# A change to a kernel

A Trainium2 kernel in Tile. Each change is traced through the code before it is run; then its result is given, and at the end why.

## The inputs

From the reference program:

~~~python
kernel_name = 'mk_conv_seq_d2_conv_nchw512_da11cf'
def setup_inputs(seed: int = 0):
    np.random.seed(seed)
    _w = jnp.asarray
    def _rec_inputs():
        import jax
        import jax.numpy as jnp
        _gk = jax.random.key(seed)
        x = -0.0002928 + 1 * jax.random.normal(jax.random.fold_in(_gk, 1), (8, 512, 32, 32), jnp.float32)
        return x
    x = _rec_inputs()
    def _L0_conv_setup():
        import jax, jax.numpy as jnp
        import numpy as np
        import math
        C = 512
        NUM_HEADS = 8
        HEAD_DIM = C // NUM_HEADS
        GROUPS = 8
        EPS = 1e-05
        key = jax.random.key(seed)
        ks = jax.random.split(key, 7)
        B, H, W = (8, 32, 32)
        x = jax.random.normal(ks[0], (B, C, H, W), dtype=jnp.float32)
        gn_scale = jax.random.normal(ks[1], (C,), dtype=jnp.float32) * 0.02 + 1.0
        gn_bias = jax.random.normal(ks[2], (C,), dtype=jnp.float32) * 0.02
        qkv_w = jax.random.normal(ks[3], (3 * C, C), dtype=jnp.float32) / math.sqrt(C)
        qkv_b = jax.random.normal(ks[4], (3 * C,), dtype=jnp.float32) * 0.02
        proj_w = jax.random.normal(ks[5], (C, C), dtype=jnp.float32) / math.sqrt(C)
        proj_b = jax.random.normal(ks[6], (C,), dtype=jnp.float32) * 0.02
        return {'x': x, 'gn_scale': gn_scale, 'gn_bias': gn_bias, 'qkv_w': qkv_w, 'qkv_b': qkv_b, 'proj_w': proj_w, 'proj_b': proj_b}
    _L0_conv_all = _L0_conv_setup()
    _L0_conv_in = {k: v for k, v in _L0_conv_all.items() if k in ('gn_scale', 'gn_bias', 'qkv_w', 'qkv_b', 'proj_w', 'proj_b', )}
    del _L0_conv_all
    def _L1_conv_setup():
        import jax, jax.numpy as jnp
        import numpy as np
        NUM_HEADS = 8
        NUM_GROUPS = 32
        EPS = 1e-05
        key = jax.random.key(seed)
        ks = jax.random.split(key, 7)
        B, C, H, W = (8, 512, 32, 32)
        x = jax.random.normal(ks[0], (B, C, H, W), dtype=jnp.float32)
        gn_w = jnp.ones((C,), dtype=jnp.float32)
        gn_b = jnp.zeros((C,), dtype=jnp.float32)
        qkv_w = jax.random.normal(ks[1], (3 * C, C), dtype=jnp.float32) * (1.0 / np.sqrt(C))
        qkv_b = jnp.zeros((3 * C,), dtype=jnp.float32)
        proj_w = jax.random.normal(ks[2], (C, C), dtype=jnp.float32) * (1.0 / np.sqrt(C))
        proj_b = jnp.zeros((C,), dtype=jnp.float32)
        return {'x': x, 'gn_w': gn_w, 'gn_b': gn_b, 'qkv_w': qkv_w, 'qkv_b': qkv_b, 'proj_w': proj_w, 'proj_b': proj_b}
    _L1_conv_all = _L1_conv_setup()
    _L1_conv_in = {k: v for k, v in _L1_conv_all.items() if k in ('gn_w', 'gn_b', 'qkv_w', 'qkv_b', 'proj_w', 'proj_b', )}
    del _L1_conv_all
    return {
        "x": x,
        "L0_conv_gn_scale": _L0_conv_in["gn_scale"],
        "L0_conv_gn_bias": _L0_conv_in["gn_bias"],
        "L0_conv_qkv_w": _L0_conv_in["qkv_w"],
        "L0_conv_qkv_b": _L0_conv_in["qkv_b"],
        "L0_conv_proj_w": _L0_conv_in["proj_w"],
        "L0_conv_proj_b": _L0_conv_in["proj_b"],
        "L1_conv_gn_w": _L1_conv_in["gn_w"],
        "L1_conv_gn_b": _L1_conv_in["gn_b"],
        "L1_conv_qkv_w": _L1_conv_in["qkv_w"],
        "L1_conv_qkv_b": _L1_conv_in["qkv_b"],
        "L1_conv_proj_w": _L1_conv_in["proj_w"],
        "L1_conv_proj_b": _L1_conv_in["proj_b"],
    }
~~~

## The kernel

This version passes the check below. Parts that the changes do not touch are left out, as marked.

~~~python
import math
from collections import deque
from contextlib import ExitStack
from functools import partial
import concourse.bass as bass
import concourse.tile as tile
from concourse import mybir
from concourse.bass import ts
from concourse.masks import make_identity
F32 = mybir.dt.float32
I32 = mybir.dt.int32
AF = mybir.ActivationFunctionType
ALU = mybir.AluOpType
AX = mybir.AxisListType
DEP = mybir.DependencyInfo(mybir.DependencyClass.Sync, mybir.DependencyReason.DATA)
P = 128
HEADS = 8
EPS = 1e-5
GROUPS = (8, 32)
GAMMA, BETA, QB, KB, VB, PB = range(6)
SUM_MIN, SUM_MAX = 2.0**-20, 2.0**60
def name_of(i):
    return getattr(i, "ins", i).name
def fast_path(ctx, tc, x, qkv_wT, proj_wT, vecs, groups, out, flag):
    nc = tc.nc
    B, C, N = x.shape
    CC = C // P
    D = C // HEADS
    NT = N // P
    FD = 512
    NH = N // FD
    H = P // 2
    FD2 = FD // 2
    BL = 32
    SCALE = 1.0 / math.sqrt(D)
    assert D == H and C == FD
    def pool(name, bufs, **kw):
        return ctx.enter_context(tc.tile_pool(name=name, bufs=bufs, **kw))
    const = pool("const", 1)
    wpool = pool("wpool", 1)
    xnpool = pool("xnpool", 1)
    aopool = pool("aopool", CC)
    vpool = pool("vpool", 1)
    qkpool = pool("qkpool", CC)
    ppool = pool("ppool", 4)
    accpool = pool("accpool", 2)
    tpool = pool("tpool", 1)
    tmppool = pool("tmppool", 2)
    trpool = pool("trpool", 2)
    rbpool = pool("rbpool", 2)
    small = pool("small", 2)
    ps = pool("ps", 1, space=bass.MemoryType.PSUM)
    dram = pool("dram", 2, space=bass.MemoryType.DRAM)
    mids = pool("mids", 1, space=bass.MemoryType.DRAM)
    sbank = [ps.tile([P, 2, FD], F32, tag=f"s{i}", name=f"s{i}") for i in range(2)]
    apair = [ps.tile([P, 2, FD], F32, tag=f"a{i}", name=f"a{i}") for i in range(2)]
    abank = [apair[i // 2][:, i % 2, :] for i in range(4)]
    turns = [t[:, i, :] for i in range(2) for t in (*sbank, *apair)]
    vec = const.tile([P, 2, 6, CC], F32, name="vec")
    gmat = const.tile([P, 2, P], F32, name="gmat")
    ones = const.tile([P, H], F32, name="ones")
    half = const.tile([P, CC], F32, name="half")
    okay = const.tile([P, 2 * BL], F32, name="okay")
    asum = const.tile([P, 2 * B * CC], F32, name="asum")
    mid = [mids.tile([C, N], F32, tag=f"mid{b}", name=f"mid{b}") for b in range(B)]
    units = [(l, b) for l in range(2) for b in range(B)]
    def gate(*insts):
        n = nc.tensor.nop(nofuse=True)
        n = getattr(n, "ins", n)
        for i in insts:
            tc.add_manual_dep(n, name_of(i), DEP, reason="tiles of the PE run independently")
    def load_x(u, tiles):
        l, b = units[u]
        src = x[b] if l == 0 else mid[b]
        for c in range(CC):
            nc.sync.dma_start(tiles[c], src[c * P : (c + 1) * P, :])
    def load_xn(u):
        t = xnpool.tile([P, CC, N], F32, tag="xn", name=f"xn_{u}")
        load_x(u, [t[:, c, :] for c in range(CC)])
        return t
    def load_res(u):
        tiles = [ppool.tile([P, N], F32, tag="p", name=f"x_{u}_{c}") for c in range(CC)]
        load_x(u, tiles)
        return tiles
    def load_weights(l):
        mats = []
        src = qkv_wT[l].rearrange("(c p) o -> p c o", p=P)
        for i in range(3):
            a = wpool.tile([P, CC, C], F32, tag=f"w{i}", name=f"w{i}_{l}")
            nc.sync.dma_start(a, src[:, :, i * C : (i + 1) * C])
            mats.append(a)
        return mats
    def mix_weights(l, mats, engine):
        lefts, parts = [], []
        add, sub = engine.tensor_add, engine.tensor_sub
        for i, a in enumerate(mats):
            a11, a12 = a[:, :2, :FD2], a[:, 2:, :FD2]
            a21, a22 = a[:, :2, FD2:], a[:, 2:, FD2:]
            s1, s2, s4 = (
                wpool.tile([P, 2, FD2], F32, tag=f"s{k}w{i}", name=f"s{k}w{i}_{l}")
                for k in (1, 2, 4)
            )
            parts += [
                partial(add, s1, a21, a22), partial(sub, s2, s1, a11),
                partial(sub, a21, a11, a21), partial(sub, s4, a12, s2),
            ]
            lefts.append({1: a11, 2: a12, 3: s4, 4: a22, 5: s1, 6: s2, 7: a21})
        return lefts, parts
    def mix_x(u, xn):
        b11, b12 = xn[:, :2, :FD], xn[:, :2, FD:]
        b21, b22 = xn[:, 2:, :FD], xn[:, 2:, FD:]
        t1, t2, t4 = (
            tpool.tile([P, 2, FD], F32, tag=f"t{k}", name=f"t{k}_{u}") for k in (1, 2, 4)
        )
        sub = nc.vector.tensor_sub
        parts = (
            lambda: sub(t1, b12, b11), lambda: sub(t2, b22, t1),
            lambda: sub(t4, b21, t2), lambda: sub(b12, b22, b12),
        )
        return {1: b11, 2: b21, 3: b22, 4: t4, 5: t1, 6: t2, 7: b12}, parts
    def load_proj(l):
        w = wpool.tile([P, CC, C], F32, tag="wproj", name=f"wproj_{l}")
        nc.sync.dma_start(w, proj_wT[l].rearrange("(c p) o -> p c o", p=P))
        return w
    def norm_parts(u, xs):
        l, _ = units[u]
        st = {}
        def work(name):
            return small.tile([P, CC], F32, tag=name, name=f"{name}_{u}")
        def stats(c, h):
            if c == 0 and h == 0:
                st["stats"] = small.tile([P, CC, NH, 6], F32, tag="stats", name=f"stats_{u}")
                st["mv"] = small.tile([P, CC, 2], F32, tag="mv", name=f"mv_{u}")
            nc.vector.bn_stats(st["stats"][:, c, h, :], xs[:, c, ts(h, FD)])
        def aggregate():
            for c in range(CC):
                st["last"] = nc.vector.bn_aggr(
                    st["mv"][:, c, :], st["stats"][:, c, :, :].rearrange("p h s -> p (h s)")
                )
        def grouped(bank, rhs, *after):
            gate(*after)
            for r in range(2):
                rows = slice(r * H, (r + 1) * H)
                nc.tensor.matmul(
                    bank[rows, :CC], gmat[rows, l, rows], rhs[rows], start=True, stop=True
                )
        def means(bank, *after):
            grouped(bank, st["mv"][:, :, 0], st["last"], *after)
            mean = st["mean"] = work("mean")
            nc.vector.tensor_copy(mean, bank[:, :CC])
            d = work("d")
            nc.vector.tensor_sub(d, st["mv"][:, :, 0], mean)
            d2 = work("d2")
            nc.vector.tensor_mul(d2, d, d)
            e = st["e"] = work("e")
            st["last"] = nc.vector.tensor_add(e, d2, st["mv"][:, :, 1])
        def variances(bank, *after):
            grouped(bank, st["e"], st["last"], *after)
            var = st["var"] = work("var")
            st["last"] = nc.vector.tensor_scalar_add(var, bank[:, :CC], EPS)
            y = st["y"] = work("y")
            nc.gpsimd.tensor_tensor(y, var, half, ALU.pow)
        def scales():
            y, var = st["y"], st["var"]
            y2 = work("y2")
            nc.vector.tensor_mul(y2, y, y)
            w = work("w")
            nc.vector.tensor_mul(w, y2, var)
            h = work("h")
            nc.vector.tensor_scalar(h, w, -0.5, 1.5, ALU.mult, ALU.add)
            rstd = work("rstd")
            nc.vector.tensor_mul(rstd, y, h)
            st["scale"] = work("scale")
            nc.vector.tensor_mul(st["scale"], rstd, vec[:, l, GAMMA, :])
            ms = work("ms")
            nc.vector.tensor_mul(ms, st["mean"], st["scale"])
            st["shift"] = work("shift")
            nc.vector.tensor_sub(st["shift"], vec[:, l, BETA, :], ms)
        def apply(c, h):
            cols = xs[:, c, ts(h, FD)]
            nc.scalar.activation(
                cols, cols, AF.Identity,
                bias=st["shift"][:, c : c + 1], scale=st["scale"][:, c : c + 1],
            )
        def apply_now(c):
            nc.vector.tensor_scalar(
                xs[:, c, :], xs[:, c, :], st["scale"][:, c : c + 1], st["shift"][:, c : c + 1],
                ALU.mult, ALU.add,
            )
        return st, stats, aggregate, means, variances, scales, apply, apply_now
    def norm_now(u, xs, between):
        _, stats, aggregate, means, variances, scales, apply, apply_now = norm_parts(u, xs)
        for c in range(CC):
            for h in range(NH):
                stats(c, h)
        aggregate()
        means(abank[0])
        variances(abank[2])
        for part in between:
            part()
        scales()
        for c in range(2):
            apply_now(c)
        for c in range(2, CC):
            for h in range(NH):
                apply(c, h)
    class Unit:
        pass
    def blocks(name, left, right, tokens, c11, others, done):
        bx, by, bz = apair[0], sbank[0], sbank[1]
        def products(bank, k, start, stop):
            a, b = left[k], right[k]
            for i in range(4 if tokens else 2):
                if tokens:
                    dst = bank[:, i // 2, (i % 2) * FD2 : (i % 2 + 1) * FD2]
                else:
                    dst = bank[:, i, :]
                for c in range(2):
                    at, moving = (b, a) if tokens else (a, b)
                    nc.tensor.matmul(
                        dst, at[:, c, ts(i, P)], moving[:, c, :],
                        start=start and c == 0 and not (tokens and i % 2),
                        stop=stop and c == 1, skip_group_check=True,
                    )
            done()
        def work(pool, tag, k):
            return pool.tile([P, 2, FD], F32, tag=tag, name=f"{k}_{name}")
        products(bx, 1, True, False)
        p1 = work(accpool, "acc", "p1")
        nc.scalar.copy(p1, bx)
        products(by, 6, True, False)
        u2 = work(trpool, "tr", "u2")
        nc.vector.tensor_add(u2, by, p1)
        products(bx, 2, False, True)
        c11(bx)
        products(by, 7, False, False)
        u3 = work(ppool, "p", "u3")
        nc.vector.tensor_add(u3, by, p1)
        products(bz, 5, True, False)
        others(1, 1, bz, u3)
        products(by, 4, False, True)
        others(1, 0, by, p1)
        products(bz, 3, False, True)
        others(0, 1, bz, u2)
    def projections(w, rest):
        u = w.u
        l, _ = units[u]
        w.last = {"q": [], "k": [], "v": []}
        g = 0
        def done():
            nonlocal g
            g += 1
            for part in rest.get(g, ()):
                part()
        for sel, bias in (("q", QB), ("k", KB)):
            tiles = [
                qkpool.tile([P, N], F32, tag=sel, name=f"{sel}_{u}_{pr}") for pr in range(CC)
            ]
            def c11(bank):
                for i in range(2):
                    w.last[sel].append(
                        nc.scalar.activation(
                            tiles[i][:, :FD], bank[:, i, :], AF.Identity,
                            bias=vec[:, l, bias, i : i + 1],
                        )
                    )
            def others(r, h, bank, more):
                for i in range(2):
                    pr = 2 * r + i
                    w.last[sel].append(
                        nc.vector.scalar_tensor_tensor(
                            tiles[pr][:, ts(h, FD)], bank[:, i, :], vec[:, l, bias, pr : pr + 1],
                            more[:, i, :], ALU.add, ALU.add,
                        )
                    )
            left = w.lefts["qk".index(sel)]
            blocks(f"{sel}_{u}", left, w.right, False, c11, others, done)
            setattr(w, sel, tiles)
        w.v = vpool.tile([P, NT, C], F32, tag="v", name=f"v_{u}")
        def of_tokens(t):
            return t.rearrange("p a (b o) -> p (a b) o", b=2)
        def v11(bank):
            w.last["v"].append(nc.scalar.copy(w.v[:, : NT // 2, :FD2], of_tokens(bank)))
        def v_others(r, h, bank, more):
            w.last["v"].append(
                nc.vector.tensor_add(
                    w.v[:, ts(h, NT // 2), ts(r, FD2)], of_tokens(bank), of_tokens(more)
                )
            )
        blocks(f"v_{u}", w.lefts[2], w.right, True, v11, v_others, done)
    def project(w, after):
        l, b = units[w.u]
        dst = mid[b] if l == 0 else out[b]
        g = 0
        for o in range(CC):
            for h in range(NH):
                bank = turns[2 + g % 2 + 4 * (g // 2 % 2)]
                for c in range(CC):
                    nc.tensor.matmul(
                        bank,
                        w.wproj[:, c, ts(o, P)],
                        w.ao[c][:, ts(h, FD)],
                        start=(c == 0),
                        stop=(c == CC - 1),
                    )
                cols = w.res[o][:, ts(h, FD)]
                w.evac = nc.vector.scalar_tensor_tensor(
                    cols, bank, vec[:, l, PB, o : o + 1], cols, ALU.add, ALU.add
                )
                after(g)
                g += 1
            nc.sync.dma_start(dst[o * P : (o + 1) * P, :], w.res[o])
    def project_last(w, rest):
        l, b = units[w.u]
        dst = mid[b] if l == 0 else out[b]
        def products(g, c):
            o, h = divmod(g, NH)
            nc.tensor.matmul(
                turns[g], w.wproj[:, c, ts(o, P)], w.ao[c][:, ts(h, FD)],
                start=(c == 0), stop=(c == CC - 1),
            )
        for g in range(CC * NH):
            for c in range(CC - 1):
                products(g, c)
        for part in rest:
            part()
        for g in range(CC * NH):
            o, h = divmod(g, NH)
            products(g, CC - 1)
            cols = w.res[o][:, ts(h, FD)]
            nc.vector.scalar_tensor_tensor(
                cols, turns[g], vec[:, l, PB, o : o + 1], cols, ALU.add, ALU.add
            )
            nc.sync.dma_start(dst[o * P : (o + 1) * P, ts(h, FD)], cols)
    def attention(w, at_step):
        u = w.u
        w.ao = [aopool.tile([P, N], F32, tag="ao", name=f"ao_{u}_{pr}") for pr in range(CC)]
        n_chunks = CC * NH
        state = {"exp": {}, "free": [[], []], "acc": {}}
        def scores(s):
            c, t = divmod(s, NT)
            pr, qh = divmod(c, NH)
            bank = sbank[s % 2]
            before = [state["exp"][s - 2]] if s >= 2 else []
            if s == 0:
                before += w.last["q"] + w.last["k"]
            gate(*before)
            for j in range(2):
                for e in range(2):
                    nc.tensor.matmul(
                        bank[e * H : (e + 1) * H, j, :],
                        w.k[pr][j * H : (j + 1) * H, t * P + e * H : t * P + (e + 1) * H],
                        w.q[pr][j * H : (j + 1) * H, ts(qh, FD)],
                        start=True,
                        stop=True,
                    )
            p = ppool.tile([P, 2, FD], F32, tag="p", name=f"p_{u}_{s}")
            state["exp"][s] = nc.scalar.activation(p, bank, AF.Exp, scale=SCALE)
            return p
        def products(s, p):
            c, t = divmod(s, NT)
            pr, qh = divmod(c, NH)
            banks = abank[2 * (c % 2) : 2 * (c % 2) + 2]
            before = [state["exp"][s]]
            if s == 0 and w.evac_before is not None:
                before.append(w.evac_before)
            if t == 0:
                before += state["free"][c % 2]
            if s == 0:
                before += w.last["v"]
            gate(*before)
            for r in range(2):
                rows = slice(r * H, (r + 1) * H)
                for j in range(2):
                    lo = pr * P + j * D
                    nc.tensor.matmul(
                        banks[r][j * H : (j + 1) * H, :],
                        w.v[rows, t, lo : lo + D],
                        p[rows, j, :],
                        start=(t == 0),
                        stop=(t == NT - 1),
                    )
        def summed(s, p):
            c, t = divmod(s, NT)
            if t == 0:
                state["first"] = p
                return
            acc = state["acc"].get(c)
            if t == 1:
                acc = accpool.tile([P, 2, FD], F32, tag="acc", name=f"acc_{u}_{c}")
                state["acc"][c] = acc
                nc.vector.tensor_add(acc, state["first"], p)
            else:
                nc.vector.tensor_add(acc, acc, p)
        def evacuate(c):
            pr, qh = divmod(c, NH)
            banks = abank[2 * (c % 2) : 2 * (c % 2) + 2]
            tmp = tmppool.tile([P, FD], F32, tag="tmp", name=f"tmp_{u}_{c}")
            i0 = nc.scalar.copy(tmp, banks[0])
            i1 = nc.vector.tensor_add(w.ao[pr][:, ts(qh, FD)], banks[1], tmp)
            state["free"][c % 2] = [i0, i1]
        def transposed(c):
            tr = trpool.tile([P, 2, FD], F32, tag="tr", name=f"tr_{u}_{c}")
            nc.vector.transpose(tr, state["acc"].pop(c))
            state["tr"] = tr
        def reduced(c):
            pr, qh = divmod(c, NH)
            if qh == 0:
                state["red"] = small.tile([P, 2, NH, FD // BL], F32, tag="red", name=f"red_{u}_{pr}")
# ... lines 410 to 413 left out
            if qh == NH - 1:
                lt = small.tile([BL, P // BL - 1, 2 * BL], F32, tag="lt", name=f"lt_{u}_{pr}")
                for k in range(1, P // BL):
                    nc.sync.dma_start(
                        lt[:, k - 1, :], red[k * BL : (k + 1) * BL].rearrange("i j h f -> i (j h f)")
                    )
                state["lt"] = lt
        def reciprocals(pr):
            def work(name):
                return small.tile([BL, 2 * BL], F32, tag=name, name=f"{name}_{u}_{pr}")
            lt = state["lt"]
            one, two, tot, rows, rec = map(work, ("one", "two", "tot", "rows", "rec"))
            nc.vector.tensor_add(
                one, state["red"][:BL].rearrange("i j h f -> i (j h f)"), lt[:, 0, :]
            )
            nc.vector.tensor_add(two, lt[:, 1, :], lt[:, 2, :])
            nc.vector.tensor_add(tot, one, two)
            nc.vector.transpose(rows, tot)
            nc.vector.reciprocal(rec, rows)
            ok = okay[:BL]
            nc.vector.scalar_tensor_tensor(ok, tot, SUM_MAX, ok, ALU.is_le, ALU.mult)
            nc.vector.scalar_tensor_tensor(ok, tot, SUM_MIN, ok, ALU.is_ge, ALU.mult)
            drec = dram.tile([2, N], F32, tag="drec", name=f"drec_{u}_{pr}")
            nc.sync.dma_start(
                drec.rearrange("j (p i) -> p j i", i=BL), rec.rearrange("p (j i) -> p j i", i=BL)
            )
            rb = rbpool.tile([P, N], F32, tag="rb", name=f"rb_{u}_{pr}")
            for j in range(2):
                nc.sync.dma_start(
                    rb[j * H : (j + 1) * H, :], drec[j : j + 1, :].to_broadcast([H, N])
                )
            state["rb"] = rb
        def divide(pr):
            col = u * CC + pr
            nc.vector.scalar_tensor_tensor(
                w.ao[pr], w.ao[pr], 1.0, state["rb"], ALU.mult, ALU.mult,
                accum_out=asum[:, col : col + 1],
            )
        def add_bias(pr, h):
            cols = w.ao[pr][:, ts(h, FD)]
            nc.scalar.activation(
                cols, cols, AF.Identity, bias=vec[:, units[u][0], VB, pr : pr + 1]
            )
        prev = None
        for s in range(n_chunks * NT):
            c, t = divmod(s, NT)
            p = scores(s)
            if prev is not None:
                products(s - 1, prev)
            if t == 0 and c > 0:
                evacuate(c - 1)
                transposed(c - 1)
            if t == 2 and c > 0:
                reduced(c - 1)
            if c % NH == 1 and t == 0 and c > 1:
                reciprocals(c // NH - 1)
            if c % NH == 1 and t == 6 and c > 1:
                divide(c // NH - 1)
            if c % NH == 1 and t == 7 and 1 < c < n_chunks - 1:
                add_bias(c // NH - 1, 0)
            if c % NH == 0 and t == 1 and c > 2:
                add_bias(c // NH - 2, 1)
            summed(s, p)
            at_step(s, state)
            prev = p
        products(n_chunks * NT - 1, prev)
        evacuate(n_chunks - 1)
        for h in range(NH):
            add_bias(CC - 2, h)
        transposed(n_chunks - 1)
        reduced(n_chunks - 1)
        def divide_last():
            divide(CC - 1)
            for h in range(NH):
                add_bias(CC - 1, h)
        return lambda: reciprocals(CC - 1), divide_last
    xn = load_xn(0)
    nc.sync.dma_start(vec, vecs.rearrange("p (l v c) -> p l v c", l=2, v=6))
    nc.sync.dma_start(gmat, groups.rearrange("l p m -> p l m"))
    mats = load_weights(0)
    wproj = load_proj(0)
    nc.vector.memset(ones, 1.0)
    nc.vector.memset(half, -0.5)
    nc.vector.memset(okay, 1.0)
    lefts, mixing_w = mix_weights(0, mats, nc.vector)
    norm_now(0, xn, mixing_w[:2])
    right, mixing = mix_x(0, xn)
    for part in mixing[:2]:
        part()
    old = None
    rest = ()
    for u in range(2 * B):
        w = Unit()
        w.u, w.right, w.lefts = u, right, lefts
        w.evac_before = None
        for part in mixing[2:]:
            part()
        if u == 0:
            rest = {g: mixing_w[2 * i + 2 : 2 * i + 4] for i, g in enumerate((1, 3, 5, 8, 10))}
        else:
            rest = {g: [part] for g, part in zip((4, 10), rest)}
        projections(w, rest)
        if old is not None:
            old.wproj = wproj
            old.res = load_res(old.u)
        nxt = None
        if u + 1 < 2 * B:
            xn = load_xn(u + 1)
            nxt = norm_parts(u + 1, xn)
            right, mixing = mix_x(u + 1, xn)
        if u == B - 1:
            lefts, mixing_w = mix_weights(1, load_weights(1), nc.gpsimd)
            for part in mixing_w:
                part()
        def stats_of(i):
            if nxt is not None and 0 <= i < CC * NH:
                nxt[1](i // NH, i % NH)
        if old is not None:
            project(old, lambda g: stats_of(g - 2))
            w.evac_before = old.evac
            for i in range(CC * NH - 2, CC * NH):
                stats_of(i)
            if old.u == B - 1:
                wproj = load_proj(1)
        late = 1 if u == 0 else 0
        def at_step(s, state):
            if nxt is None:
                return
            st, stats, aggregate, means, variances, scales, apply, _ = nxt
            c, t = divmod(s, NT)
            c -= late
            pair = 1 - late
            free = state["free"][pair]
            if u == 0 and NT // 2 <= s < NT:
                for i in range(2):
                    stats_of(2 * (s - NT // 2) + i)
            if c == 0 and t == 1:
                aggregate()
            elif c == 0 and t == 3:
                means(abank[2 * pair], *(free or [w.evac_before]))
                free[:] = [st["last"]]
            elif c == 0 and t == 6:
                variances(abank[2 * pair], *free)
                free[:] = [st["last"]]
            elif c == 1 and t == 3:
                scales()
            elif 2 <= c < 2 + CC and t in (2, 5):
                apply(c - 2, int(t == 5))
            elif c == 2 + CC and t in (2, 5):
                mixing[int(t == 5)]()
        rest = attention(w, at_step)
        old = w
    old.res = load_res(old.u)
    old.wproj = wproj
    project_last(old, rest)
    fin = small.tile([P, 2 * B * CC], F32, tag="fin", name="fin", bufs=1)
    nc.vector.tensor_scalar(fin, asum, 0.0, 0.0, ALU.mult, ALU.is_equal)
    low = small.tile([P, 2], F32, tag="low", name="low", bufs=1)
    nc.vector.tensor_reduce(low[:, 0:1], fin, AX.X, ALU.min)
    nc.vector.tensor_reduce(low[:, 1:2], okay, AX.X, ALU.min)
    both = small.tile([P, 1], F32, tag="both", name="both", bufs=1)
    nc.vector.tensor_mul(both, low[:, 0:1], low[:, 1:2])
    nc.tensor.matmul(abank[0][:1, :1], both, ones[:, :1], start=True, stop=True)
    nc.vector.tensor_copy(flag, abank[0][:1, :1])
def general_path(ctx, tc, x, qkv_wT, proj_wT, vecs, groups, out):
    nc = tc.nc
    B, C, N = x.shape
    CC = C // P
    D = C // HEADS
    NT = N // P
    FD = 512
    NH = N // FD
    QC = 256
    KT = FD // P
    SCALE = 1.0 / math.sqrt(D)
    def pool(name, bufs, **kw):
        return ctx.enter_context(tc.tile_pool(name="g" + name, bufs=bufs, **kw))
# ... lines 591 to 593 left out
    aopool = pool("aopool", CC)
    vpool = pool("vpool", NT)
    qkpool = pool("qkpool", 1)
    ppool = pool("ppool", 2)
    ptpool = pool("ptpool", 2)
    small = pool("small", 2)
    ps_s = pool("ps_s", 2, space=bass.MemoryType.PSUM)
    ps_1 = pool("ps_1", 4, space=bass.MemoryType.PSUM)
    def bank(name):
        return ps_1.tile([P, FD], F32, tag="bank", name="g" + name)
    vec = const.tile([P, 2, 6, CC], F32, name="gvec")
    nc.sync.dma_start(vec, vecs.rearrange("p (l v c) -> p l v c", l=2, v=6))
    gmat = const.tile([P, 2, P], F32, name="ggmat")
    nc.sync.dma_start(gmat, groups.rearrange("l p m -> p l m"))
    wqkv, wproj = [], []
    for l in range(2):
        w = const.tile([P, CC, 3 * C], F32, name=f"gwqkv_{l}")
        nc.sync.dma_start(w, qkv_wT[l].rearrange("(c p) o -> p c o", p=P))
        wqkv.append(w)
        w = const.tile([P, CC, C], F32, name=f"gwproj_{l}")
        nc.sync.dma_start(w, proj_wT[l].rearrange("(c p) o -> p c o", p=P))
        wproj.append(w)
    ident = const.tile([P, P], F32, name="gident")
    make_identity(nc, ident)
    def group_norm(l, xs):
        def work(name, *shape):
            return small.tile([P, *(shape or (CC,))], F32, tag=name, name=f"g{name}_{l}")
# ... lines 621 to 652 left out
        scale = work("scale")
# ... lines 654 to 658 left out
        xn = []
        for c in range(CC):
            t = xnpool.tile([P, N], F32, tag="xn", name=f"gxn_{l}_{c}")
# ... lines 662 to 666 left out
    def layer(l, b, xs):
        xn = group_norm(l, xs)
        vT = []
        for t in range(NT):
# ... lines 671 to 676 left out
            v = vpool.tile([P, C], F32, tag="v", name=f"gv_{l}_{t}")
# ... lines 678 to 680 left out
        for pr in range(CC):
            q = qkpool.tile([P, N], F32, tag="q", name=f"gq_{l}_{pr}")
            k = qkpool.tile([P, N], F32, tag="k", name=f"gk_{l}_{pr}")
            ao = aopool.tile([P, N], F32, tag="ao", name=f"gao_{l}_{pr}")
# ... lines 685 to 703 left out
            for chunk in range(N // QC):
                pav = bank(f"pav_{l}_{pr}_{chunk}")
                for j in range(2):
                    rows = slice(j * D, (j + 1) * D)
                    pts = ptpool.tile([P, NT, QC], F32, tag="pts", name=f"gpts_{l}_{pr}_{chunk}_{j}")
                    for col in range(QC // P):
                        i = chunk * (QC // P) + col
                        name = f"{l}_{pr}_{i}_{j}"
                        s = ps_s.tile([P, N], F32, tag="s", name=f"gs_{name}")
# ... lines 713 to 717 left out
                        nmax = small.tile([P, 1], F32, tag="nmax", name=f"gnmax_{name}")
                        nc.vector.tensor_reduce(nmax, s, AX.X, ALU.max, negate=True)
                        p = ppool.tile([P, N], F32, tag="p", name=f"gp_{name}")
                        sums = small.tile([P, 1], F32, tag="sums", name=f"gsums_{name}")
                        nc.scalar.activation(p, s, AF.Exp, bias=nmax, accum_out=sums)
                        rsum = small.tile([P, 1], F32, tag="rsum", name=f"grsum_{name}")
# ... lines 724 to 754 left out
    with tc.For_i(0, B, 1) as b:
        xs = []
        for c in range(CC):
            t = xpool.tile([P, N], F32, tag="x", name=f"gx_{c}")
# ... lines 759 to 766 left out
def attention_blocks_kernel(tc, x, qkv_wT, proj_wT, vecs, groups, out):
    nc = tc.nc
    with tc.tile_pool(name="flag", bufs=1) as keep:
        flag = keep.tile([1, 1], I32, name="flag")
        with ExitStack() as ctx:
            ctx.enter_context(tc.manual_schedule())
            fast_path(ctx, tc, x, qkv_wT, proj_wT, vecs, groups, out, flag)
        good = nc.values_load(flag[0:1, 0:1], min_val=0, max_val=P)
        with tc.If(good < P):
            with ExitStack() as ctx:
                general_path(ctx, tc, x, qkv_wT, proj_wT, vecs, groups, out)
def kernel(**inputs):
# ... lines 779 to 782 left out
    B, C, H, W = given["x"].shape
# ... lines 784 to 806 left out
    aps = {
        name: nc.dram_tensor(name, a.shape, mybir.dt.from_np(a.dtype), kind="ExternalInput").ap()
        for name, a in arrays.items()
    }
    out = nc.dram_tensor("out_dram", (B, C, H * W), F32, kind="ExternalOutput").ap()
# ... lines 812 to 824 left out
~~~

## The check

Each version is built for the chip and then run in the instruction-level simulator with its race detector on. The run must end, and the outputs must be finite and agree with the reference within bounds. A version can fail by a data race, a semaphore race, a deadlock, NaN or inf, wrong values, a read of memory that it has not written, or a refusal by the build. The simulator fills memory that was never written with NaN and refuses most reads of bytes that still belong to an earlier tile. Tile gives a tile its slot at its first write; tiles of one tag take their slots in the order in which the code first writes them, while other ready work may be reordered; a deadlock over slots is found when the kernel is built. The race detector takes semaphore waits and drains, with what follows from them, as order. Queue order serves between TensorE's matmuls and transposes, except in the row-tile case below; on another engine it does not order a compute instruction's write after an earlier compute instruction's read, whatever the distance. It also counts as data races, when nothing orders them, two engines on one PSUM bank and 32-partition quadrant, reads included; two matmuls from different row tiles of one tiling mode into one bank and quadrant; and two Pool instructions in which different Q7 cores both read or both write the same 16 partitions, the cores being counted from each operand's start partition. A wait on an engine's compute instruction covers its earlier compute instructions. Most reads of SBUF or PSUM bytes last written under another tensor's name are refused, padding included.

## Change 1, to the kernel above

~~~diff
--- before.py
+++ after.py
@@ -39,7 +39,7 @@
     const = pool("const", 1)
     wpool = pool("wpool", 1)
     xnpool = pool("xnpool", 1)
-    aopool = pool("aopool", CC)
+    aopool = pool("aopool", 1)
     vpool = pool("vpool", 1)
     qkpool = pool("qkpool", CC)
     ppool = pool("ppool", 4)
@@ -47,7 +47,7 @@
     tpool = pool("tpool", 1)
     tmppool = pool("tmppool", 2)
     trpool = pool("trpool", 2)
-    rbpool = pool("rbpool", 2)
+    rbpool = pool("rbpool", 1)
     small = pool("small", 2)
     ps = pool("ps", 1, space=bass.MemoryType.PSUM)
     dram = pool("dram", 2, space=bass.MemoryType.DRAM)
@@ -90,10 +90,10 @@
             nc.sync.dma_start(a, src[:, :, i * C : (i + 1) * C])
             mats.append(a)
         return mats
-    def mix_weights(l, mats, engine):
+    def mix_weights(l, mats, engine, first=0):
         lefts, parts = [], []
         add, sub = engine.tensor_add, engine.tensor_sub
-        for i, a in enumerate(mats):
+        for i, a in enumerate(mats, first):
             a11, a12 = a[:, :2, :FD2], a[:, 2:, :FD2]
             a21, a22 = a[:, :2, FD2:], a[:, 2:, FD2:]
             s1, s2, s4 = (
@@ -106,20 +106,21 @@
             ]
             lefts.append({1: a11, 2: a12, 3: s4, 4: a22, 5: s1, 6: s2, 7: a21})
         return lefts, parts
-    def mix_x(u, xn):
-        b11, b12 = xn[:, :2, :FD], xn[:, :2, FD:]
-        b21, b22 = xn[:, 2:, :FD], xn[:, 2:, FD:]
+    def mix_right(name, low, high):
+        b11, b12 = low[:, :, :FD], low[:, :, FD:]
+        b21, b22 = high[:, :, :FD], high[:, :, FD:]
         t1, t2, t4 = (
-            tpool.tile([P, 2, FD], F32, tag=f"t{k}", name=f"t{k}_{u}") for k in (1, 2, 4)
+            tpool.tile([P, 2, FD], F32, tag=f"{name[0]}{k}", name=f"{name}_t{k}")
+            for k in (1, 2, 4)
         )
         sub = nc.vector.tensor_sub
         parts = (
-            lambda: sub(t1, b12, b11), lambda: sub(t2, b22, t1),
-            lambda: sub(t4, b21, t2), lambda: sub(b12, b22, b12),
+            partial(sub, t1, b12, b11), partial(sub, t2, b22, t1),
+            partial(sub, t4, b21, t2), partial(sub, b12, b22, b12),
         )
         return {1: b11, 2: b21, 3: b22, 4: t4, 5: t1, 6: t2, 7: b12}, parts
-    def load_proj(l):
-        w = wpool.tile([P, CC, C], F32, tag="wproj", name=f"wproj_{l}")
+    def load_proj(l, tag):
+        w = wpool.tile([P, CC, C], F32, tag=tag, name=f"wproj_{l}_{tag}")
         nc.sync.dma_start(w, proj_wT[l].rearrange("(c p) o -> p c o", p=P))
         return w
     def norm_parts(u, xs):
@@ -207,7 +208,8 @@
     class Unit:
         pass
     def blocks(name, left, right, tokens, c11, others, done):
-        bx, by, bz = apair[0], sbank[0], sbank[1]
+        bx, by, bz = apair[0], sbank[0], apair[1]
+        sums = []
         def products(bank, k, start, stop):
             a, b = left[k], right[k]
             for i in range(4 if tokens else 2):
@@ -222,32 +224,39 @@
                         start=start and c == 0 and not (tokens and i % 2),
                         stop=stop and c == 1, skip_group_check=True,
                     )
-            done()
         def work(pool, tag, k):
-            return pool.tile([P, 2, FD], F32, tag=tag, name=f"{k}_{name}")
+            sums.append(pool.tile([P, 2, FD], F32, tag=tag, name=f"{k}_{name}"))
+            return sums[-1]
         products(bx, 1, True, False)
         p1 = work(accpool, "acc", "p1")
         nc.scalar.copy(p1, bx)
+        done(sums)
         products(by, 6, True, False)
         u2 = work(trpool, "tr", "u2")
         nc.vector.tensor_add(u2, by, p1)
+        done(sums)
         products(bx, 2, False, True)
         c11(bx)
+        done(sums)
         products(by, 7, False, False)
         u3 = work(ppool, "p", "u3")
         nc.vector.tensor_add(u3, by, p1)
+        done(sums)
         products(bz, 5, True, False)
         others(1, 1, bz, u3)
+        done(sums)
         products(by, 4, False, True)
         others(1, 0, by, p1)
+        done(sums)
         products(bz, 3, False, True)
         others(0, 1, bz, u2)
+        done(sums)
     def projections(w, rest):
         u = w.u
         l, _ = units[u]
         w.last = {"q": [], "k": [], "v": []}
         g = 0
-        def done():
+        def done(_):
             nonlocal g
             g += 1
             for part in rest.get(g, ()):
@@ -292,31 +301,47 @@
         l, b = units[w.u]
         dst = mid[b] if l == 0 else out[b]
         g = 0
-        for o in range(CC):
-            for h in range(NH):
-                bank = turns[2 + g % 2 + 4 * (g // 2 % 2)]
-                for c in range(CC):
-                    nc.tensor.matmul(
-                        bank,
-                        w.wproj[:, c, ts(o, P)],
-                        w.ao[c][:, ts(h, FD)],
-                        start=(c == 0),
-                        stop=(c == CC - 1),
-                    )
-                cols = w.res[o][:, ts(h, FD)]
-                w.evac = nc.vector.scalar_tensor_tensor(
-                    cols, bank, vec[:, l, PB, o : o + 1], cols, ALU.add, ALU.add
+        def plus(to, o, cols, more):
+            return nc.vector.scalar_tensor_tensor(
+                to, cols, vec[:, l, PB, o : o + 1], more, ALU.add, ALU.add
+            )
+        def done(sums):
+            nonlocal g
+            g += 1
+            for i in range(2):
+                if g == 2:
+                    u2 = sums[1][:, i, :]
+                    plus(u2, i, w.res[i][:, FD:], u2)
+                elif g == 4:
+                    u3 = sums[2][:, i, :]
+                    plus(u3, 2 + i, w.res[2 + i][:, FD:], u3)
+                elif g == 5:
+                    p1 = sums[0][:, i, :]
+                    plus(p1, 2 + i, w.res[2 + i][:, :FD], p1)
+            after(g)
+        def store(o, h):
+            nc.sync.dma_start(dst[o * P : (o + 1) * P, ts(h, FD)], w.res[o][:, ts(h, FD)])
+        def c11(bank):
+            for i in range(2):
+                cols = w.res[i][:, :FD]
+                plus(cols, i, bank[:, i, :], cols)
+                store(i, 0)
+        def others(r, h, bank, more):
+            for i in range(2):
+                o = 2 * r + i
+                w.evac[h] = nc.vector.tensor_add(
+                    w.res[o][:, ts(h, FD)], bank[:, i, :], more[:, i, :]
                 )
-                after(g)
-                g += 1
-            nc.sync.dma_start(dst[o * P : (o + 1) * P, :], w.res[o])
+                store(o, h)
+        w.evac = [None, None]
+        blocks(f"o_{w.u}", w.left, w.right_o, False, c11, others, done)
     def project_last(w, rest):
         l, b = units[w.u]
         dst = mid[b] if l == 0 else out[b]
         def products(g, c):
             o, h = divmod(g, NH)
             nc.tensor.matmul(
-                turns[g], w.wproj[:, c, ts(o, P)], w.ao[c][:, ts(h, FD)],
+                turns[g], w.wproj[:, c, ts(o, P)], w.ao[c // 2][:, c % 2, ts(h, FD)],
                 start=(c == 0), stop=(c == CC - 1),
             )
         for g in range(CC * NH):
@@ -334,16 +359,28 @@
             nc.sync.dma_start(dst[o * P : (o + 1) * P, ts(h, FD)], cols)
     def attention(w, at_step):
         u = w.u
-        w.ao = [aopool.tile([P, N], F32, tag="ao", name=f"ao_{u}_{pr}") for pr in range(CC)]
+        w.ao = [
+            aopool.tile([P, 2, N], F32, tag=f"ao{i}", name=f"ao_{u}_{i}") for i in range(2)
+        ]
         n_chunks = CC * NH
-        state = {"exp": {}, "free": [[], []], "acc": {}}
+        n_steps = n_chunks * NT
+        state = {"exp": [], "p": [], "free": [[], []], "acc": {}}
         def scores(s):
             c, t = divmod(s, NT)
             pr, qh = divmod(c, NH)
-            bank = sbank[s % 2]
-            before = [state["exp"][s - 2]] if s >= 2 else []
+            if s < 6:
+                bank = (*sbank, apair[1])[s % 3]
+                before = state["exp"][s - 3 : s - 2] if s >= 3 else []
+            elif s == n_steps - 1:
+                bank = apair[0]
+                before = state["free"][0]
+            else:
+                bank = sbank[s % 2]
+                before = [state["exp"][s - (3 if s < 8 else 2)]]
             if s == 0:
-                before += w.last["q"] + w.last["k"]
+                before = before + w.last["q"] + w.last["k"] + w.evac_before[:1]
+            elif s == 2:
+                before = before + w.evac_before
             gate(*before)
             for j in range(2):
                 for e in range(2):
@@ -355,19 +392,20 @@
                         stop=True,
                     )
             p = ppool.tile([P, 2, FD], F32, tag="p", name=f"p_{u}_{s}")
-            state["exp"][s] = nc.scalar.activation(p, bank, AF.Exp, scale=SCALE)
+            exp = nc.scalar.activation(p, bank, AF.Exp, scale=SCALE)
+            state["exp"].append(exp)
+            state["p"].append(p)
             return p
-        def products(s, p):
+        def products(s):
+            p = state["p"][s]
             c, t = divmod(s, NT)
             pr, qh = divmod(c, NH)
             banks = abank[2 * (c % 2) : 2 * (c % 2) + 2]
             before = [state["exp"][s]]
-            if s == 0 and w.evac_before is not None:
-                before.append(w.evac_before)
             if t == 0:
                 before += state["free"][c % 2]
             if s == 0:
-                before += w.last["v"]
+                before += w.last["v"] + w.evac_before
             gate(*before)
             for r in range(2):
                 rows = slice(r * H, (r + 1) * H)
@@ -397,7 +435,7 @@
             banks = abank[2 * (c % 2) : 2 * (c % 2) + 2]
             tmp = tmppool.tile([P, FD], F32, tag="tmp", name=f"tmp_{u}_{c}")
             i0 = nc.scalar.copy(tmp, banks[0])
-            i1 = nc.vector.tensor_add(w.ao[pr][:, ts(qh, FD)], banks[1], tmp)
+            i1 = nc.vector.tensor_add(w.ao[pr // 2][:, pr % 2, ts(qh, FD)], banks[1], tmp)
             state["free"][c % 2] = [i0, i1]
         def transposed(c):
             tr = trpool.tile([P, 2, FD], F32, tag="tr", name=f"tr_{u}_{c}")
@@ -420,7 +458,7 @@
                 state["lt"] = lt
         def reciprocals(pr):
             def work(name):
-                return small.tile([BL, 2 * BL], F32, tag=name, name=f"{name}_{u}_{pr}")
+                return small.tile([BL, 2 * BL], F32, tag=name, name=f"{name}_{u}_{pr}", bufs=1)
             lt = state["lt"]
             one, two, tot, rows, rec = map(work, ("one", "two", "tot", "rows", "rec"))
             nc.vector.tensor_add(
@@ -446,20 +484,24 @@
         def divide(pr):
             col = u * CC + pr
             nc.vector.scalar_tensor_tensor(
-                w.ao[pr], w.ao[pr], 1.0, state["rb"], ALU.mult, ALU.mult,
+                w.ao[pr // 2][:, pr % 2, :], w.ao[pr // 2][:, pr % 2, :], 1.0, state["rb"], ALU.mult, ALU.mult,
                 accum_out=asum[:, col : col + 1],
             )
         def add_bias(pr, h):
-            cols = w.ao[pr][:, ts(h, FD)]
+            cols = w.ao[pr // 2][:, pr % 2, ts(h, FD)]
             nc.scalar.activation(
                 cols, cols, AF.Identity, bias=vec[:, units[u][0], VB, pr : pr + 1]
             )
-        prev = None
-        for s in range(n_chunks * NT):
+        follow = {s: [s - 1] for s in range(NT, n_steps)}
+        follow.update({s: [s - 2] for s in range(2, NT - 1)})
+        follow[NT - 1] = [NT - 3, NT - 2]
+        follow[n_steps - 2] = []
+        follow[n_steps - 1] = [n_steps - 3, n_steps - 2]
+        for s in range(n_steps):
             c, t = divmod(s, NT)
             p = scores(s)
-            if prev is not None:
-                products(s - 1, prev)
+            for done in follow.get(s, ()):
+                products(done)
             if t == 0 and c > 0:
                 evacuate(c - 1)
                 transposed(c - 1)
@@ -469,14 +511,11 @@
                 reciprocals(c // NH - 1)
             if c % NH == 1 and t == 6 and c > 1:
                 divide(c // NH - 1)
-            if c % NH == 1 and t == 7 and 1 < c < n_chunks - 1:
-                add_bias(c // NH - 1, 0)
-            if c % NH == 0 and t == 1 and c > 2:
-                add_bias(c // NH - 2, 1)
+            if c % NH == 0 and t in (2, 3) and c > 2:
+                add_bias(c // NH - 2, t - 2)
             summed(s, p)
             at_step(s, state)
-            prev = p
-        products(n_chunks * NT - 1, prev)
+        products(n_steps - 1)
         evacuate(n_chunks - 1)
         for h in range(NH):
             add_bias(CC - 2, h)
@@ -486,86 +525,83 @@
             divide(CC - 1)
             for h in range(NH):
                 add_bias(CC - 1, h)
-        return lambda: reciprocals(CC - 1), divide_last
+        w.right_o, mixing = mix_right(f"o_{u}", *w.ao)
+        return {4: [lambda: reciprocals(CC - 1)], 10: [divide_last], 12: mixing[:2], 14: mixing[2:]}
     xn = load_xn(0)
     nc.sync.dma_start(vec, vecs.rearrange("p (l v c) -> p l v c", l=2, v=6))
     nc.sync.dma_start(gmat, groups.rearrange("l p m -> p l m"))
-    mats = load_weights(0)
-    wproj = load_proj(0)
+    lefts, mixing_w = mix_weights(0, load_weights(0), nc.vector)
+    (left_o,), mixing_o = mix_weights(0, [load_proj(0, "wproj")], nc.vector, 3)
     nc.vector.memset(ones, 1.0)
     nc.vector.memset(half, -0.5)
     nc.vector.memset(okay, 1.0)
-    lefts, mixing_w = mix_weights(0, mats, nc.vector)
     norm_now(0, xn, mixing_w[:2])
-    right, mixing = mix_x(0, xn)
+    right, mixing = mix_right("x_0", xn[:, :2], xn[:, 2:])
     for part in mixing[:2]:
         part()
+    rest = {g: mixing_w[2 * i + 2 : 2 * i + 4] for i, g in enumerate((1, 3, 5, 8, 10))}
+    rest[12] = mixing_o
     old = None
-    rest = ()
     for u in range(2 * B):
         w = Unit()
         w.u, w.right, w.lefts = u, right, lefts
-        w.evac_before = None
+        w.evac_before = []
         for part in mixing[2:]:
             part()
-        if u == 0:
-            rest = {g: mixing_w[2 * i + 2 : 2 * i + 4] for i, g in enumerate((1, 3, 5, 8, 10))}
-        else:
-            rest = {g: [part] for g, part in zip((4, 10), rest)}
+        if u == B + 1:
+            rest[16] = mixing_o
         projections(w, rest)
         if old is not None:
-            old.wproj = wproj
             old.res = load_res(old.u)
         nxt = None
         if u + 1 < 2 * B:
             xn = load_xn(u + 1)
             nxt = norm_parts(u + 1, xn)
-            right, mixing = mix_x(u + 1, xn)
+            right, mixing = mix_right(f"x_{u + 1}", xn[:, :2], xn[:, 2:])
         if u == B - 1:
             lefts, mixing_w = mix_weights(1, load_weights(1), nc.gpsimd)
             for part in mixing_w:
                 part()
-        def stats_of(i):
-            if nxt is not None and 0 <= i < CC * NH:
+        def stats_of(*which):
+            for i in which if nxt is not None else ():
                 nxt[1](i // NH, i % NH)
         if old is not None:
-            project(old, lambda g: stats_of(g - 2))
+            old.left = left_o
+            stats_after = {3: (0, 1, 2), 4: (3,), 6: (4, 5), 7: (6, 7)}
+            project(old, lambda g: stats_of(*stats_after.get(g, ())))
             w.evac_before = old.evac
-            for i in range(CC * NH - 2, CC * NH):
-                stats_of(i)
             if old.u == B - 1:
-                wproj = load_proj(1)
+                (left_o,), mixing_o = mix_weights(1, [load_proj(1, "wproj")], nc.vector, 3)
         late = 1 if u == 0 else 0
         def at_step(s, state):
             if nxt is None:
                 return
             st, stats, aggregate, means, variances, scales, apply, _ = nxt
             c, t = divmod(s, NT)
+            pair = (c + 1) % 2
+            free = state["free"][pair]
             c -= late
-            pair = 1 - late
-            free = state["free"][pair]
             if u == 0 and NT // 2 <= s < NT:
-                for i in range(2):
-                    stats_of(2 * (s - NT // 2) + i)
-            if c == 0 and t == 1:
+                stats_of(2 * s - NT, 2 * s - NT + 1)
+            if c == 1 and t == 1:
                 aggregate()
-            elif c == 0 and t == 3:
-                means(abank[2 * pair], *(free or [w.evac_before]))
+            elif c == 1 and t == 3:
+                means(abank[2 * pair], *free)
                 free[:] = [st["last"]]
-            elif c == 0 and t == 6:
+            elif c == 1 and t == 5:
                 variances(abank[2 * pair], *free)
                 free[:] = [st["last"]]
-            elif c == 1 and t == 3:
+            elif c == 2 and t == 0:
                 scales()
-            elif 2 <= c < 2 + CC and t in (2, 5):
-                apply(c - 2, int(t == 5))
+            elif 2 <= c < 2 + CC and t in (4, 6):
+                apply(c - 2, int(t == 6))
             elif c == 2 + CC and t in (2, 5):
                 mixing[int(t == 5)]()
         rest = attention(w, at_step)
         old = w
     old.res = load_res(old.u)
-    old.wproj = wproj
-    project_last(old, rest)
+    old.wproj = load_proj(1, "w0")
+    project_last(old, [part for g in (4, 10) for part in rest[g]])
     fin = small.tile([P, 2 * B * CC], F32, tag="fin", name="fin", bufs=1)
     nc.vector.tensor_scalar(fin, asum, 0.0, 0.0, ALU.mult, ALU.is_equal)
     low = small.tile([P, 2], F32, tag="low", name="low", bufs=1)
~~~

### Trace

1. The diff, in order.
 - `aopool` 4→1 bufs; `rbpool` 2→1.
 - `mix_weights` gains `first`, so the projection weights get tags `s1w3`, `s2w3`, `s4w3`.
 - `mix_x` becomes `mix_right`, with tags `x1/x2/x4` and `o1/o2/o4` in `tpool`.
 - `load_proj` takes a tag.
 - `blocks`: `bz` is `apair[1]`; `sums` collects p1, u2, u3; `done(sums)` runs after each evacuation.
 - `project` is rewritten on `blocks` (seven products); `w.res` is both addend and result; stores go by halves.
 - `project_last` indexes the new `ao` shape.
 - `attention`: `ao` is two `[P, 2, N]` tiles; scores rotate over three banks for s < 6, and the last one uses `apair[0]`; `follow` sets when products run; `add_bias` moves; a dict is returned.
 - `reciprocals`: five tags at `bufs=1`.
 - Driver: `rest` as a dict, `mixing_o`, `stats_after`, new norm steps, `load_proj(1, "w0")`.

2. Does SBUF still fit? Bytes per partition, rounding small tiles up to 32.
 - Flag 32, const 2016.
 - wpool 4 × 8192 + 12 × 2048 = 57344.
 - xn, ao, v, p: 4 × 16384 = 65536. q and k 32768.
 - acc 8192, tpool 6 × 4096 = 24576, tmp 4096, tr 8192, rb 4096.
 - small: 2 × (192 + 32 + 13·32 + 256 + 768) = 3328, plus five at 256 = 1280, plus fin, low, both 320, so 4928.
 - The total is 211776. The Trainium skill's SBUF page gives 224 − 16, about 208 KiB usable. There are about 1,200 bytes to spare, so the sum fits under that figure. Part of `reduced` is left out; its printed tiles are counted.

3. Do the mixed weights come in time? `mixing_w` has 12 parts. `norm_now` does parts 0 and 1; g = 1, 3, 5, 8, 10 do the other ten. For q the product order is 1, 6, 2, 7, 5, 4, 3. Factor 7 (`a21`) is needed at the fourth product and written after g = 1. For k, parts 4 to 7 run at g = 3 and 5, before g = 8. For v, parts 8 to 11 run by g = 10, before group 15. `mixing_o` runs at g = 12 of u = 0. Layer 1's copy is loaded at u = B, after layer 0's last `project`, and mixed by `rest[16]` at u = B + 1 (groups run to 21), before `project` of unit B. The weights are in order.

4. Is `ao` biased and divided before it is mixed? `add_bias` at c = 4 and 6 serves pr 0 and 1, whose `divide` came at c = 3 and 5, t = 6. Pr 2 is divided at c = 7, t = 6 and biased after the loop. Pr 3 is handled in `divide_last` at g = 10. The `ao` mixing follows at g = 12 and 14, before `project`. `rb` with one slot: each `divide(pr)` precedes the next `reciprocals`. The last unit takes only groups 4 and 10, so `project_last` sees unmixed `ao`, and `wproj_1_w0` is a fresh, unmixed load. These closures hold.

5. Do attention's p tiles fit four slots? Products trail by two for s = 2 to 6, s = 7 does 5 and 6, and s = 8 onward does s − 1. Score s = 4 needs the slot of p_0, whose product ran at s = 2 and whose sum came at s = 1. At the end, s = 62 does none and s = 63 does 61 and 62. At s = 62 the slot of p_58 is free. No deadlock arises here.

6. PSUM order for the new score banks: s = 2 and s = 5 use `apair[1]`. Its next matmul user is chunk 1's products at s = 8, gated on `exp[8]`; ScalarE is FIFO and a wait on exp 8 covers exp 5. The last score on `apair[0]` is gated on `free[0]`, set by `evacuate(6)`, or by the norm's `st["last"]` if later. At s = 0 the gate names `evac_before[:1]`, the last h = 0 read, of `by`; at s = 2 it adds the h = 1 read of `bz`. Nothing is found.

7. Tag `p` inside the new `project`: how many tiles must be live at once? `ppool = pool("ppool", 4)` is unchanged. Before `project`, `old.res = load_res(old.u)` writes `tiles = [ppool.tile([P, N], F32, tag="p", ...) for c in range(CC)]`, four tiles by DMA, filling all four slots. `project` then calls `blocks(f"o_{w.u}", ...)`, and inside it `u3 = work(ppool, "p", "u3")` asks for a fifth tile of tag `p`. Its first write is `nc.vector.tensor_add(u3, by, p1)`, after product 7.

8. Could any res tile be released before that write? Trace u = 1, old.u = 0:
 - g = 2: `plus(u2, i, w.res[i][:, FD:], u2)` reads res[0] and res[1]. Then `c11` writes and stores their left halves.
 - u3's first write stands here.
 - g = 4, after u3: `plus(u3, 2 + i, w.res[2 + i][:, FD:], u3)` reads res[2] and res[3].
 - g = 5: `others(1, 1, bz, u3)` writes and stores their right halves, then `plus(p1, 2 + i, w.res[2 + i][:, :FD], p1)` reads their left halves.
 - `others(1, 0, by, p1)` writes and stores their left halves.
 - `others(0, 1, bz, u2)` comes last and writes and stores the right halves of res[0] and res[1].
 Every one of the four res tiles has an accessor after u3's first write. A slot is released only once all accessors of its tile are done.

9. Could a different order break the cycle? Tiles of one tag take slots in code order of first writes. The four DMAs of `load_res` come first, then u3, so u3 cannot overtake them. Res[2] and res[3] cannot finish early: their g = 4 `plus` and `others(1, 1, bz, u3)` read u3 itself. Res[0] and res[1] end with `others(0, 1, bz, u2)`. It reads no u3, but it stands later on VectorE, and its bank `bz` carries product 5, which `others(1, 1, bz, u3)` must read before product 3 adds to it. So u3 waits on a release that in turn waits on u3. In the old `project` no u3 existed, so four slots held the four res tiles. In `projections` u3 does come from `ppool`, but `load_res` follows those calls, so there the four slots suffice.

10. The other sums: p1 takes `accpool` (2 slots), and u2 takes `trpool` (2 slots); earlier users of both finish beforehand. Only tag `p` is short, by one slot.

11. Weighing. The space sum is tight but fits. The closures over weights, `ao`, biases and the score gates hold. The slot cycle in the first `project` is certain on every schedule and would be met while the kernel is built, before any simulated value or race. The forecast is a deadlock over slots of tag `p`.

Verdict before the run: it deadlocks (chance of passing: 3 in 100).

### Result

The version deadlocked.

~~~text
DeadlockException: Deadlock detected!
Tile u3_o_0_1650 (needed by I-1651, InstTensorTensor from kernel.py::243) is waiting for a slot of tag 'p' of pool 'ppool' (bufs=4); all of that tag's slots are held by x_0_0_1603, x_0_1_1604, x_0_2_1605, x_0_3_1606.
If the tiles on a line above must be live at the same time, raise bufs= for their tag or give some of them another tag.
  line 848, in kernel: with tile.TileContext(nc) as tc:
~~~

## Trying a fix

Steps 7 to 9 of the trace found this. The message's `u3_o_0_1650` is the fifth tile of tag `p` in `ppool` (bufs=4), and the holders `x_0_0_1603`, `x_0_1_1604`, `x_0_2_1605` and `x_0_3_1606` are the four tiles of `load_res`.

~~~diff
--- before.py
+++ after.py
@@ -240,5 +240,5 @@
         done(sums)
         products(by, 7, False, False)
-        u3 = work(ppool, "p", "u3")
+        u3 = work(accpool, "acc", "u3")
         nc.vector.tensor_add(u3, by, p1)
         done(sums)
~~~

Tag `acc` has two slots of the same tile size: `p1` takes one and `u3` the other, while `load_res` keeps all four of `p`. Both sums end before the next `blocks` call or the first `acc` of attention, and every older `acc` tile is already transposed. SBUF stays at 211776 bytes, where a fifth `p` slot of 4096 would exceed the about 1,200 spare. The rotated score banks remain unrun, so a hidden PSUM race is the main risk. Chance of passing: 80 in 100.

The patched version passed the check.

The pass confirms that the second `acc` slot can hold `u3`; the patched version was not run on a chip. The patch cures the fault. The `u3` tiles of `projections` move to `acc` as well, so `p1` and `u3` of successive `blocks` calls share its two slots. By the same count the second slot of `tr` would also do, but that version was not run. "every older `acc` tile is already transposed" is false: the sums of `projections` are read by `others` and `v_others`.

## Why change 1 failed

Tiles of one tag that must be live together need a slot each, and a slot is free only after its tile's last accessor. The rule comes from the code and the message. In the earlier kernel `blocks` ran only in `projections`, before `load_res`, and the old `project` had no `u3`, so the four slots of `p` held only the res tiles there.

On a chip. The build stops while the instructions are being ordered, so no program exists and nothing reaches a chip.

The trace in hindsight. The forecast was right. Steps 7 to 9 decided it: the count of tiles in tag `p`, the accessors after u3's first write, and the cycle through `bz`. The space sum of step 2 recounts to 211776 bytes, about 1,200 below the page's figure of about 208 KiB, with the left-out lines of `reduced` as its only unseen part. The result confirms the slot count; the patched version's pass settles, in the simulator, the doubts about weights, `ao` biases, score gates and space, since it leaves those lines unchanged and u3 uses a slot that `accpool` already had.

To carry over. When a helper that allocates from a shared tag gains a new caller, count the tiles of that tag already live at the call. If they fill all the slots, check whether at least one of them can have its last access without waiting for the new tile, directly or through other instructions; if none can, the build deadlocks.
